# Residual and centring moved onto the matmul path, on-chip buffers made single, and the last chunk split into a wide and a narrow section

A Trainium2 kernel in raw Bass, reviewed for correctness before it was run.

## The reference

~~~python
import numpy as np
import jax
import jax.numpy as jnp
def _softmax(x, axis=-1):
    return jax.nn.softmax(x, axis=axis)
def _gelu(x):
    return jax.nn.gelu(x, approximate=True)
def _silu(x):
    return jax.nn.silu(x)
def _sigmoid(x):
    return jax.nn.sigmoid(x)
def _layernorm(x, axis=-1, eps=1e-05):
    m = jnp.mean(x, axis=axis, keepdims=True)
    v = jnp.var(x, axis=axis, keepdims=True)
    return (x - m) / jnp.sqrt(v + eps)
def _scatter_add(tgt, idx, src, axis=0):
    return tgt.at[idx].add(src)
def _segment_sum(src, seg, n):
    return jax.ops.segment_sum(src, seg, n)
kernel_name = 'mk_adj_resnorm_d1_adj_r2_c5ffcf'
def setup_inputs(seed: int=0):
    np.random.seed(seed)
    _w = jnp.asarray
    def _rec_inputs():
        import jax
        import jax.numpy as jnp
        _gk = jax.random.key(seed)
        x = -0.000929 + 1 * jax.random.normal(jax.random.fold_in(_gk, 1), (8192, 64), jnp.float32)
        _w = (1.0 + jnp.arange(8192, dtype=jnp.float32)) ** (-0.5)
        _w = _w / _w.mean()
        _pij = jnp.clip(0.00195312 * _w[:, None] * _w[None, :], 0.0, 1.0)
        _a = jax.random.uniform(jax.random.fold_in(_gk, 2), (8192, 8192)) < _pij
        _a = jnp.logical_or(_a, jnp.eye(8192, dtype=bool))
        _af = _a.astype(jnp.float32)
        _af = _af * jax.random.uniform(jax.random.fold_in(_gk, 3), (8192, 8192), jnp.float32, 0.05, 1)
        adj = _af
        return (x, adj)
    x, adj = _rec_inputs()
    def _L0_gnn_setup():
        import jax, jax.numpy as jnp
        import numpy as np
        P_DROP = 0.1
        key = jax.random.key(seed)
        k1, k2, k3 = jax.random.split(key, 3)
        N, D = (8192, 64)
        x = jax.random.normal(k1, (N, D), dtype=jnp.float32)
        adj = jax.random.uniform(k2, (N, N), dtype=jnp.float32)
        u = jax.random.uniform(k3, (N, D), dtype=jnp.float32)
        return {'x': x, 'adj': adj, 'u': u}
    _L0_gnn_all = _L0_gnn_setup()
    _L0_gnn_in = {k: v for k, v in _L0_gnn_all.items() if k in ('u',)}
    del _L0_gnn_all
    return {'x': x, 'adj': adj, 'L0_gnn_u': _L0_gnn_in['u']}
def reference(x, adj, L0_gnn_u):
    import jax
    import jax.numpy as jnp
    def _L0_gnn_ref(x, adj, u):
        import jax, jax.numpy as jnp
        import numpy as np
        P_DROP = 0.1
        keep = (u >= P_DROP).astype(x.dtype)
        x_drop = x * keep / (1.0 - P_DROP)
        return jnp.matmul(adj, x_drop)
    x = _layernorm(x + _L0_gnn_ref(x, adj, L0_gnn_u), axis=-1)
    return x
_drawn_inputs = setup_inputs
def setup_inputs(seed=0):
    import zlib
    import numpy as np
    out = dict(_drawn_inputs(seed))
    spreads = {}
    factors = {}
    for name, (base, spread) in spreads.items():
        noise = np.random.default_rng([zlib.crc32(name.encode()), seed]).standard_normal(out[name].shape)
        drawn = base * np.exp(spread * noise) if base else spread * noise
        out[name] = jnp.asarray(drawn.astype(out[name].dtype))
    for name, factor in factors.items():
        out[name] = (out[name] * factor).astype(out[name].dtype)
    return out
~~~

## The kernel before

This version passed the check below.

~~~python
from contextlib import ExitStack
import concourse.bass as bass
from concourse import mybir
P = 128
N = 8192
D = 64
ROWS = N // P
HALF = 512
CHUNK = 2 * HALF
CHUNKS = N // CHUNK
CB = CHUNK // P
TB = 4
TILES = ROWS // TB
SLOTS = 8
ROUNDS = CHUNKS * TILES // SLOTS
XPARTS = 4
XB = ROWS // XPARTS
P_DROP = 0.1
EPS = 1e-5
def build(nc, x, adj_tiles, u, out):
    f32 = mybir.dt.float32
    ALU = mybir.AluOpType
    ACT = mybir.ActivationFunctionType
    AX = mybir.AxisListType
    x_rows = x.rearrange("(p b) d -> p (b d)", p=P)
    u_rows = u.rearrange("(p b) d -> p (b d)", p=P)
    out_rows = out.rearrange("(p b) d -> p (b d)", p=P)
    with ExitStack() as ctx:
        def sb(name, shape):
            return ctx.enter_context(nc.sbuf_tensor(name, shape, f32))
        def sem(name):
            return ctx.enter_context(nc.semaphore(name))
        adj_ring = sb("adj_ring", [P, SLOTS, TB, CHUNK])
        x_sb = sb("x_sb", [P, ROWS * D])
        xd = sb("xd", [P, ROWS, D])
        xd_flat = xd[:, :, :].rearrange("p b d -> p (b d)")
        ident = sb("ident", [P, P])
        aggT = sb("aggT", [P, 2, HALF])
        z = sb("z", [P, 2, CB, D])
        y = sb("y", [P, 2, CB, D])
        sq = sb("sq", [P, CB, D])
        row_sum = sb("row_sum", [P, CB])
        sq_sum = sb("sq_sum", [P, CB])
        var = sb("var", [P, CB])
        std = sb("std", [P, CB])
        rstd = sb("rstd", [P, CB])
        acc = [ctx.enter_context(nc.psum_tensor(f"acc{i}", [P, HALF], f32)) for i in range(2)]
        agg = [ctx.enter_context(nc.psum_tensor(f"agg{i}", [P, CB * D], f32)) for i in range(2)]
        x_loaded = [sem(f"x_loaded{i}") for i in range(XPARTS)]
        adj_loaded = [sem(f"adj_loaded{i}") for i in range(SLOTS)]
        tile_used = sem("tile_used")
        mask_ready = sem("mask_ready")
        xd_ready = sem("xd_ready")
        ident_zero = sem("ident_zero")
        ident_ready = sem("ident_ready")
        acc_copied = sem("acc_copied")
        agg_ready = sem("agg_ready")
        dve_step = sem("dve_step")
        squares_ready = sem("squares_ready")
        std_ready = sem("std_ready")
        out_stored = sem("out_stored")
        RESID, SUM, CENTER, SQSUM, VAR, RSTD, SCALE = range(1, 8)
        DVE_STEPS = 7
        block = ctx.enter_context(nc.Block())
        @block.sync
        def _(sp):
            for i in range(XPARTS):
                part = slice(i * XB * D, (i + 1) * XB * D)
                sp.dma_start(xd_flat[:, part], u_rows[:, part]).then_inc(x_loaded[i], 16)
                sp.dma_start(x_sb[:, part], x_rows[:, part]).then_inc(x_loaded[i], 16)
                if i == 0:
                    sp.dma_start(adj_ring[:, 0], adj_tiles[0]).then_inc(adj_loaded[0], 16)
            for s in range(1, SLOTS):
                sp.dma_start(adj_ring[:, s], adj_tiles[s]).then_inc(adj_loaded[s], 16)
            with sp.Fori(1, ROUNDS) as r:
                for s in range(SLOTS):
                    sp.wait_ge(tile_used, (r - 1) * SLOTS + s + 1)
                    sp.dma_start(adj_ring[:, s], adj_tiles[r * SLOTS + s]).then_inc(adj_loaded[s], 16)
        @block.gpsimd
        def _(pool):
            nc.gpsimd.memset(ident[:, :], 0.0).then_inc(ident_zero, 1)
            pool.wait_ge(ident_zero, 1)
            nc.gpsimd.affine_select(out=ident[:, :], in_=ident[:, :], compare_op=ALU.not_equal, fill=1.0,
                                    base=0, pattern=[[-1, P]], channel_multiplier=1).then_inc(ident_ready, 1)
        def multiply(pe, g, bank):
            for t in range(TILES):
                pe.wait_ge(adj_loaded[t % SLOTS], (g * (TILES // SLOTS) + t // SLOTS + 1) * 16)
                for b in range(TB):
                    k = t * TB + b
                    for h in range(2):
                        last = nc.tensor.matmul(bank[h * D:(h + 1) * D, :], xd[:, k, :],
                                                adj_ring[:, t % SLOTS, b, h * HALF:(h + 1) * HALF],
                                                start=(k == 0), stop=(k == ROWS - 1))
                last.then_inc(tile_used, 1)
        def turn_back(pe, g, par):
            pe.wait_ge(acc_copied, g + 1)
            for k in range(HALF // P):
                last = nc.tensor.transpose(agg[par][:, k * P:(k + 1) * P],
                                           aggT[:, par, k * P:(k + 1) * P], ident[:, :])
            last.then_inc(agg_ready, 1)
        @block.tensor
        def _(pe):
            pe.wait_ge(ident_ready, 1)
            pe.wait_ge(xd_ready, XPARTS)
            with pe.Fori(0, CHUNKS // 2) as gg:
                for par in range(2):
                    multiply(pe, gg * 2 + par, acc[par])
                    turn_back(pe, gg * 2 + par, par)
        @block.scalar
        def _(act):
            with act.Fori(0, CHUNKS // 2) as gg:
                for par in range(2):
                    g = gg * 2 + par
                    act.wait_ge(tile_used, (g + 1) * TILES)
                    nc.scalar.copy(aggT[:, par, :], acc[par][:, :]).then_inc(acc_copied, 1)
                    act.wait_ge(dve_step, g * DVE_STEPS + CENTER)
                    nc.scalar.activation(sq[:, :, :], z[:, par], ACT.Square).then_inc(squares_ready, 1)
                    act.wait_ge(dve_step, g * DVE_STEPS + VAR)
                    nc.scalar.activation(std[:, :], var[:, :], ACT.Sqrt).then_inc(std_ready, 1)
                    act.wait_ge(dve_step, g * DVE_STEPS + SCALE)
                    rows = bass.ds(g * (CB * D), CB * D)
                    act.dma_start(out_rows[:, rows], y[:, par].rearrange("p b d -> p (b d)")).then_inc(out_stored, 16)
                    act.wait_ge(out_stored, (g + 1) * 16)
        @block.vector
        def _(dve):
            for i in range(XPARTS):
                part = slice(i * XB * D, (i + 1) * XB * D)
                dve.wait_ge(x_loaded[i], 32)
                nc.vector.tensor_scalar(xd_flat[:, part], xd_flat[:, part], P_DROP, 1.0 / (1.0 - P_DROP),
                                        ALU.is_ge, ALU.mult).then_inc(mask_ready, 1)
                dve.wait_ge(mask_ready, i + 1)
                nc.vector.tensor_tensor(xd_flat[:, part], x_sb[:, part], xd_flat[:, part],
                                        ALU.mult).then_inc(xd_ready, 1)
            with dve.Fori(0, CHUNKS // 2) as gg:
                for par in range(2):
                    g = gg * 2 + par
                    done = g * DVE_STEPS
                    z3 = z[:, par]
                    def over_d(stat):
                        return stat[:, :].unsqueeze(2).to_broadcast([P, CB, D])
                    dve.wait_ge(agg_ready, g + 1)
                    nc.vector.tensor_tensor(z3, agg[par][:, :].rearrange("p (b d) -> p b d", d=D),
                                            x_sb[:, bass.ds(g * (CB * D), CB * D)].rearrange("p (b d) -> p b d", d=D),
                                            ALU.add).then_inc(dve_step, 1)
                    dve.wait_ge(dve_step, done + RESID)
                    nc.vector.tensor_reduce(row_sum[:, :], z3, AX.X, ALU.add).then_inc(dve_step, 1)
                    dve.wait_ge(dve_step, done + SUM)
                    nc.vector.scalar_tensor_tensor(z3, over_d(row_sum), -1.0 / D, z3,
                                                   ALU.mult, ALU.add).then_inc(dve_step, 1)
                    dve.wait_ge(squares_ready, g + 1)
                    nc.vector.tensor_reduce(sq_sum[:, :], sq[:, :, :], AX.X, ALU.add).then_inc(dve_step, 1)
                    dve.wait_ge(dve_step, done + SQSUM)
                    nc.vector.tensor_scalar(var[:, :], sq_sum[:, :], 1.0 / D, EPS,
                                            ALU.mult, ALU.add).then_inc(dve_step, 1)
                    dve.wait_ge(std_ready, g + 1)
                    nc.vector.reciprocal(rstd[:, :], std[:, :]).then_inc(dve_step, 1)
                    dve.wait_ge(dve_step, done + RSTD)
                    nc.vector.tensor_tensor(y[:, par], z3, over_d(rstd), ALU.mult).then_inc(dve_step, 1)
def kernel(x, adj, L0_gnn_u):
    import numpy as np
    import concourse.bacc as bacc
    from concourse.bass_utils import run_bass_kernel_spmd
    f32 = mybir.dt.float32
    adj_tiles = np.asarray(adj).reshape(P, CHUNKS, HALF // P, 2, P, TILES, TB).transpose(1, 5, 4, 6, 3, 2, 0)
    adj_tiles = np.ascontiguousarray(adj_tiles).reshape(CHUNKS * TILES, P, TB, CHUNK)
    nc = bacc.Bacc("TRN2", target_bir_lowering=False, num_devices=1)
    arrays = {"x": np.ascontiguousarray(x), "adj_tiles": adj_tiles, "u": np.ascontiguousarray(L0_gnn_u)}
    args = [nc.dram_tensor(n, a.shape, f32, kind="ExternalInput").ap() for n, a in arrays.items()]
    out = nc.dram_tensor("out", (N, D), f32, kind="ExternalOutput").ap()
    build(nc, *args, out)
    r = run_bass_kernel_spmd(nc, [arrays], core_ids=[0])
    return r.results[0]["out"]
~~~

## The change

The change shortens the work that follows each chunk's matmuls. `x` is centred once, put into PSUM by an identity matmul, and the aggregate is turned back through `centre` = I − 1/D per 64×64 block, so `z` arrives already centred with the residual added. VectorE is left with a sum of squares, a reciprocal and a multiply, while ScalarE folds 1/D and eps into its Sqrt. The last of the eight chunks is split into 384 and 128 columns, with shrinking final loads, so that little work remains after the last DMA.

~~~diff
--- before.py
+++ after.py
@@ -11,14 +11,18 @@
 CB = CHUNK // P
 TB = 4
 TILES = ROWS // TB
 SLOTS = 8
-ROUNDS = CHUNKS * TILES // SLOTS
+LOOPED = CHUNKS - 1
+ROUNDS = LOOPED * TILES // SLOTS
+NARROW = P
+WIDE = HALF - NARROW
+NARROW_LOADS = [16, 16, 16, 8, 4, 4]
 XPARTS = 4
 XB = ROWS // XPARTS
 P_DROP = 0.1
 EPS = 1e-5
-def build(nc, x, adj_tiles, u, out):
+def build(nc, x, adj_tiles, adj_wide, adj_narrow, u, out):
     f32 = mybir.dt.float32
     ALU = mybir.AluOpType
     ACT = mybir.ActivationFunctionType
     AX = mybir.AxisListType
@@ -29,143 +33,202 @@
         def sb(name, shape):
             return ctx.enter_context(nc.sbuf_tensor(name, shape, f32))
         def sem(name):
             return ctx.enter_context(nc.semaphore(name))
-        adj_ring = sb("adj_ring", [P, SLOTS, TB, CHUNK])
-        x_sb = sb("x_sb", [P, ROWS * D])
+        adj_ring = sb("adj_ring", [P, SLOTS, TB * CHUNK])
+        xc = sb("xc", [P, ROWS, D])
         xd = sb("xd", [P, ROWS, D])
+        xc_flat = xc[:, :, :].rearrange("p b d -> p (b d)")
         xd_flat = xd[:, :, :].rearrange("p b d -> p (b d)")
         ident = sb("ident", [P, P])
-        aggT = sb("aggT", [P, 2, HALF])
-        z = sb("z", [P, 2, CB, D])
-        y = sb("y", [P, 2, CB, D])
+        centre = sb("centre", [P, P])
+        eps = sb("eps", [P, 1])
+        x_sum = sb("x_sum", [P, ROWS])
+        aggT = sb("aggT", [P, HALF])
         sq = sb("sq", [P, CB, D])
-        row_sum = sb("row_sum", [P, CB])
         sq_sum = sb("sq_sum", [P, CB])
-        var = sb("var", [P, CB])
         std = sb("std", [P, CB])
         rstd = sb("rstd", [P, CB])
-        acc = [ctx.enter_context(nc.psum_tensor(f"acc{i}", [P, HALF], f32)) for i in range(2)]
-        agg = [ctx.enter_context(nc.psum_tensor(f"agg{i}", [P, CB * D], f32)) for i in range(2)]
+        y = sb("y", [P, CB, D])
+        acc = ctx.enter_context(nc.psum_tensor("acc", [P, HALF], f32))
+        z = ctx.enter_context(nc.psum_tensor("z", [P, CB, D], f32))
+        z_flat = z[:, :, :].rearrange("p b d -> p (b d)")
         x_loaded = [sem(f"x_loaded{i}") for i in range(XPARTS)]
         adj_loaded = [sem(f"adj_loaded{i}") for i in range(SLOTS)]
         tile_used = sem("tile_used")
         mask_ready = sem("mask_ready")
         xd_ready = sem("xd_ready")
+        x_summed = sem("x_summed")
         ident_zero = sem("ident_zero")
+        blocks_set = sem("blocks_set")
+        eps_ready = sem("eps_ready")
         ident_ready = sem("ident_ready")
+        centre_ready = sem("centre_ready")
         acc_copied = sem("acc_copied")
-        agg_ready = sem("agg_ready")
-        dve_step = sem("dve_step")
+        z_ready = sem("z_ready")
         squares_ready = sem("squares_ready")
+        sq_summed = sem("sq_summed")
         std_ready = sem("std_ready")
+        rstd_ready = sem("rstd_ready")
+        z_begin = sem("z_begin")
         out_stored = sem("out_stored")
-        RESID, SUM, CENTER, SQSUM, VAR, RSTD, SCALE = range(1, 8)
-        DVE_STEPS = 7
         block = ctx.enter_context(nc.Block())
         @block.sync
         def _(sp):
             for i in range(XPARTS):
                 part = slice(i * XB * D, (i + 1) * XB * D)
                 sp.dma_start(xd_flat[:, part], u_rows[:, part]).then_inc(x_loaded[i], 16)
-                sp.dma_start(x_sb[:, part], x_rows[:, part]).then_inc(x_loaded[i], 16)
-                if i == 0:
-                    sp.dma_start(adj_ring[:, 0], adj_tiles[0]).then_inc(adj_loaded[0], 16)
-            for s in range(1, SLOTS):
+                sp.dma_start(xc_flat[:, part], x_rows[:, part]).then_inc(x_loaded[i], 16)
+            for s in range(SLOTS):
                 sp.dma_start(adj_ring[:, s], adj_tiles[s]).then_inc(adj_loaded[s], 16)
             with sp.Fori(1, ROUNDS) as r:
                 for s in range(SLOTS):
                     sp.wait_ge(tile_used, (r - 1) * SLOTS + s + 1)
                     sp.dma_start(adj_ring[:, s], adj_tiles[r * SLOTS + s]).then_inc(adj_loaded[s], 16)
+            n = LOOPED * TILES
+            for t in range(TILES):
+                sp.wait_ge(tile_used, n - SLOTS + 1)
+                sp.dma_start(adj_ring[:, n % SLOTS, 0:TB * 2 * WIDE], adj_wide[t]).then_inc(adj_loaded[n % SLOTS], 16)
+                n += 1
+            first = 0
+            for blocks in NARROW_LOADS:
+                sp.wait_ge(tile_used, n - SLOTS + 1)
+                size = blocks * 2 * NARROW
+                sp.dma_start(adj_ring[:, n % SLOTS, 0:size],
+                             adj_narrow[first * P:first * P + P * size].rearrange("(p c) -> p c", p=P)
+                             ).then_inc(adj_loaded[n % SLOTS], 16)
+                first += size
+                n += 1
         @block.gpsimd
         def _(pool):
             nc.gpsimd.memset(ident[:, :], 0.0).then_inc(ident_zero, 1)
             pool.wait_ge(ident_zero, 1)
             nc.gpsimd.affine_select(out=ident[:, :], in_=ident[:, :], compare_op=ALU.not_equal, fill=1.0,
                                     base=0, pattern=[[-1, P]], channel_multiplier=1).then_inc(ident_ready, 1)
-        def multiply(pe, g, bank):
-            for t in range(TILES):
-                pe.wait_ge(adj_loaded[t % SLOTS], (g * (TILES // SLOTS) + t // SLOTS + 1) * 16)
-                for b in range(TB):
-                    k = t * TB + b
-                    for h in range(2):
-                        last = nc.tensor.matmul(bank[h * D:(h + 1) * D, :], xd[:, k, :],
-                                                adj_ring[:, t % SLOTS, b, h * HALF:(h + 1) * HALF],
-                                                start=(k == 0), stop=(k == ROWS - 1))
-                last.then_inc(tile_used, 1)
-        def turn_back(pe, g, par):
-            pe.wait_ge(acc_copied, g + 1)
-            for k in range(HALF // P):
-                last = nc.tensor.transpose(agg[par][:, k * P:(k + 1) * P],
-                                           aggT[:, par, k * P:(k + 1) * P], ident[:, :])
-            last.then_inc(agg_ready, 1)
+        def multiply(pe, slot, blocks, first, width):
+            for b in range(blocks):
+                for h in range(2):
+                    col = (b * 2 + h) * width
+                    last = nc.tensor.matmul(acc[h * D:(h + 1) * D, 0:width], xd[:, first + b, :],
+                                            adj_ring[:, slot, col:col + width],
+                                            start=(first + b == 0), stop=(first + b == ROWS - 1))
+            last.then_inc(tile_used, 1)
+        def start_z(pe, section, row0, width):
+            pe.wait_ge(z_begin, section + 1)
+            nc.tensor.matmul(z_flat[:, 0:2 * width // P * D], ident[:, :],
+                             xc_flat[:, bass.ds(row0 * D, 2 * width // P * D)], start=True, stop=False)
+        def turn_back(pe, section, width):
+            pe.wait_ge(acc_copied, section + 1)
+            for k in range(width // P):
+                last = nc.tensor.matmul(z_flat[:, k * P:(k + 1) * P], aggT[:, k * P:(k + 1) * P], centre[:, :],
+                                        start=False, stop=(k == width // P - 1))
+            last.then_inc(z_ready, 1)
         @block.tensor
         def _(pe):
             pe.wait_ge(ident_ready, 1)
+            pe.wait_ge(centre_ready, 1)
             pe.wait_ge(xd_ready, XPARTS)
-            with pe.Fori(0, CHUNKS // 2) as gg:
-                for par in range(2):
-                    multiply(pe, gg * 2 + par, acc[par])
-                    turn_back(pe, gg * 2 + par, par)
+            with pe.Fori(0, LOOPED) as g:
+                for t in range(TILES):
+                    pe.wait_ge(adj_loaded[t % SLOTS], (g * (TILES // SLOTS) + t // SLOTS + 1) * 16)
+                    if t == TILES - 1:
+                        start_z(pe, g, g * CB, HALF)
+                    multiply(pe, t % SLOTS, TB, t * TB, HALF)
+                turn_back(pe, g, HALF)
+            n = LOOPED * TILES
+            for t in range(TILES):
+                pe.wait_ge(adj_loaded[n % SLOTS], (n // SLOTS + 1) * 16)
+                if t == TILES - 1:
+                    start_z(pe, LOOPED, LOOPED * CB, WIDE)
+                multiply(pe, n % SLOTS, TB, t * TB, WIDE)
+                n += 1
+            turn_back(pe, LOOPED, WIDE)
+            first = 0
+            for blocks in NARROW_LOADS:
+                if first + blocks == ROWS:
+                    start_z(pe, LOOPED + 1, ROWS - 2 * NARROW // P, NARROW)
+                pe.wait_ge(adj_loaded[n % SLOTS], (n // SLOTS + 1) * 16)
+                multiply(pe, n % SLOTS, blocks, first, NARROW)
+                first += blocks
+                n += 1
+            turn_back(pe, LOOPED + 1, NARROW)
+        def act_section(act, section, loads, row0, width):
+            cb = 2 * width // P
+            act.wait_ge(tile_used, loads)
+            nc.scalar.copy(aggT[:, 0:width], acc[:, 0:width]).then_inc(acc_copied, 1)
+            act.wait_ge(z_ready, section + 1)
+            nc.scalar.activation(sq[:, 0:cb], z[:, 0:cb], ACT.Square).then_inc(squares_ready, 1)
+            act.wait_ge(sq_summed, section + 1)
+            nc.scalar.activation(std[:, 0:cb], sq_sum[:, 0:cb], ACT.Sqrt,
+                                 scale=1.0 / D, bias=eps[:, :]).then_inc(std_ready, 1)
+            act.wait_ge(z_begin, section + 2)
+            act.dma_start(out_rows[:, bass.ds(row0 * D, cb * D)],
+                          y[:, 0:cb].rearrange("p b d -> p (b d)")).then_inc(out_stored, 16)
+            act.wait_ge(out_stored, (section + 1) * 16)
         @block.scalar
         def _(act):
-            with act.Fori(0, CHUNKS // 2) as gg:
-                for par in range(2):
-                    g = gg * 2 + par
-                    act.wait_ge(tile_used, (g + 1) * TILES)
-                    nc.scalar.copy(aggT[:, par, :], acc[par][:, :]).then_inc(acc_copied, 1)
-                    act.wait_ge(dve_step, g * DVE_STEPS + CENTER)
-                    nc.scalar.activation(sq[:, :, :], z[:, par], ACT.Square).then_inc(squares_ready, 1)
-                    act.wait_ge(dve_step, g * DVE_STEPS + VAR)
-                    nc.scalar.activation(std[:, :], var[:, :], ACT.Sqrt).then_inc(std_ready, 1)
-                    act.wait_ge(dve_step, g * DVE_STEPS + SCALE)
-                    rows = bass.ds(g * (CB * D), CB * D)
-                    act.dma_start(out_rows[:, rows], y[:, par].rearrange("p b d -> p (b d)")).then_inc(out_stored, 16)
-                    act.wait_ge(out_stored, (g + 1) * 16)
+            act.wait_ge(eps_ready, 1)
+            with act.Fori(0, LOOPED) as g:
+                act_section(act, g, (g + 1) * TILES, g * CB, HALF)
+            act_section(act, LOOPED, CHUNKS * TILES, LOOPED * CB, WIDE)
+            act_section(act, LOOPED + 1, CHUNKS * TILES + len(NARROW_LOADS), ROWS - 2 * NARROW // P, NARROW)
+        def dve_section(dve, section, width):
+            cb = 2 * width // P
+            dve.wait_ge(squares_ready, section + 1)
+            nc.vector.tensor_reduce(sq_sum[:, 0:cb], sq[:, 0:cb], AX.X, ALU.add).then_inc(sq_summed, 1)
+            dve.wait_ge(std_ready, section + 1)
+            nc.vector.reciprocal(rstd[:, 0:cb], std[:, 0:cb]).then_inc(rstd_ready, 1)
+            dve.wait_ge(rstd_ready, section + 1)
+            nc.vector.tensor_tensor(y[:, 0:cb], z[:, 0:cb], rstd[:, 0:cb].unsqueeze(2).to_broadcast([P, cb, D]),
+                                    ALU.mult).then_inc(z_begin, 1)
         @block.vector
         def _(dve):
+            nc.vector.memset(eps[:, :], EPS).then_inc(eps_ready, 1)
+            for a in range(2):
+                for b in range(2):
+                    nc.vector.memset(centre[a * D:(a + 1) * D, b * D:(b + 1) * D],
+                                     -1.0 / D if a == b else 0.0).then_inc(blocks_set, 1)
+            dve.wait_ge(blocks_set, 4)
+            dve.wait_ge(ident_ready, 1)
+            nc.vector.tensor_tensor(centre[:, :], centre[:, :], ident[:, :], ALU.add).then_inc(centre_ready, 1)
             for i in range(XPARTS):
                 part = slice(i * XB * D, (i + 1) * XB * D)
                 dve.wait_ge(x_loaded[i], 32)
                 nc.vector.tensor_scalar(xd_flat[:, part], xd_flat[:, part], P_DROP, 1.0 / (1.0 - P_DROP),
                                         ALU.is_ge, ALU.mult).then_inc(mask_ready, 1)
                 dve.wait_ge(mask_ready, i + 1)
-                nc.vector.tensor_tensor(xd_flat[:, part], x_sb[:, part], xd_flat[:, part],
+                nc.vector.tensor_tensor(xd_flat[:, part], xc_flat[:, part], xd_flat[:, part],
                                         ALU.mult).then_inc(xd_ready, 1)
-            with dve.Fori(0, CHUNKS // 2) as gg:
-                for par in range(2):
-                    g = gg * 2 + par
-                    done = g * DVE_STEPS
-                    z3 = z[:, par]
-                    def over_d(stat):
-                        return stat[:, :].unsqueeze(2).to_broadcast([P, CB, D])
-                    dve.wait_ge(agg_ready, g + 1)
-                    nc.vector.tensor_tensor(z3, agg[par][:, :].rearrange("p (b d) -> p b d", d=D),
-                                            x_sb[:, bass.ds(g * (CB * D), CB * D)].rearrange("p (b d) -> p b d", d=D),
-                                            ALU.add).then_inc(dve_step, 1)
-                    dve.wait_ge(dve_step, done + RESID)
-                    nc.vector.tensor_reduce(row_sum[:, :], z3, AX.X, ALU.add).then_inc(dve_step, 1)
-                    dve.wait_ge(dve_step, done + SUM)
-                    nc.vector.scalar_tensor_tensor(z3, over_d(row_sum), -1.0 / D, z3,
-                                                   ALU.mult, ALU.add).then_inc(dve_step, 1)
-                    dve.wait_ge(squares_ready, g + 1)
-                    nc.vector.tensor_reduce(sq_sum[:, :], sq[:, :, :], AX.X, ALU.add).then_inc(dve_step, 1)
-                    dve.wait_ge(dve_step, done + SQSUM)
-                    nc.vector.tensor_scalar(var[:, :], sq_sum[:, :], 1.0 / D, EPS,
-                                            ALU.mult, ALU.add).then_inc(dve_step, 1)
-                    dve.wait_ge(std_ready, g + 1)
-                    nc.vector.reciprocal(rstd[:, :], std[:, :]).then_inc(dve_step, 1)
-                    dve.wait_ge(dve_step, done + RSTD)
-                    nc.vector.tensor_tensor(y[:, par], z3, over_d(rstd), ALU.mult).then_inc(dve_step, 1)
+            nc.vector.tensor_reduce(x_sum[:, :], xc[:, :, :], AX.X, ALU.add).then_inc(x_summed, 1)
+            dve.wait_ge(x_summed, 1)
+            dve.wait_ge(xd_ready, XPARTS)
+            nc.vector.scalar_tensor_tensor(xc[:, :, :], x_sum[:, :].unsqueeze(2).to_broadcast([P, ROWS, D]),
+                                           -1.0 / D, xc[:, :, :], ALU.mult, ALU.add).then_inc(z_begin, 1)
+            with dve.Fori(0, LOOPED) as g:
+                dve_section(dve, g, HALF)
+            dve_section(dve, LOOPED, WIDE)
+            dve_section(dve, LOOPED + 1, NARROW)
 def kernel(x, adj, L0_gnn_u):
     import numpy as np
     import concourse.bacc as bacc
     from concourse.bass_utils import run_bass_kernel_spmd
+    by_block = np.asarray(adj).reshape(P, CHUNKS, HALF // P, 2, P, ROWS).transpose(1, 5, 4, 3, 2, 0)
+    looped, last = by_block[:LOOPED], by_block[LOOPED]
+    wide = WIDE // P
+    def loads(a, blocks):
+        a = a.reshape(a.shape[:-5] + (a.shape[-5] // blocks, blocks) + a.shape[-4:])
+        return np.ascontiguousarray(np.swapaxes(a, -5, -4))
+    adj_tiles = loads(looped, TB).reshape(LOOPED * TILES, P, TB * CHUNK)
+    adj_wide = loads(last[:, :, :, :wide], TB).reshape(TILES, P, TB * 2 * WIDE)
+    pieces, first = [], 0
+    for blocks in NARROW_LOADS:
+        pieces.append(loads(last[first:first + blocks, :, :, wide:], blocks).reshape(-1))
+        first += blocks
+    adj_narrow = np.concatenate(pieces)
+    nc = bacc.Bacc("TRN2", target_bir_lowering=False, num_devices=1)
+    arrays = {"x": np.ascontiguousarray(x), "adj_tiles": adj_tiles, "adj_wide": adj_wide,
+              "adj_narrow": adj_narrow, "u": np.ascontiguousarray(L0_gnn_u)}
     f32 = mybir.dt.float32
-    adj_tiles = np.asarray(adj).reshape(P, CHUNKS, HALF // P, 2, P, TILES, TB).transpose(1, 5, 4, 6, 3, 2, 0)
-    adj_tiles = np.ascontiguousarray(adj_tiles).reshape(CHUNKS * TILES, P, TB, CHUNK)
-    nc = bacc.Bacc("TRN2", target_bir_lowering=False, num_devices=1)
-    arrays = {"x": np.ascontiguousarray(x), "adj_tiles": adj_tiles, "u": np.ascontiguousarray(L0_gnn_u)}
     args = [nc.dram_tensor(n, a.shape, f32, kind="ExternalInput").ap() for n, a in arrays.items()]
     out = nc.dram_tensor("out", (N, D), f32, kind="ExternalOutput").ap()
     build(nc, *args, out)
     r = run_bass_kernel_spmd(nc, [arrays], core_ids=[0])
~~~

## The check

The check is the build for the chip, then a run in the instruction-level simulator with its race detector on. The run must end, and the outputs must be finite and agree with the reference within bounds. The ways it can end:

A. it passes
B. a data race: two accesses to the same memory (SBUF, PSUM or DRAM) that nothing orders, a PSUM bank conflict among them
C. a semaphore race: a wait that different increments can meet, or an increment or clear that is not ordered with a wait and can change what the wait sees
D. deadlock or hang: instructions wait on each other for ever, whether the build finds the cycle, the simulator stops, or the run times out
E. NaN or inf turns up in an output or on the way
F. wrong values: finite, but they differ from the reference by more than the check allows
G. a read of memory that was never written or still holds another tile's data, or an access out of bounds
H. the build refuses the kernel: no space, an operand or instruction that the hardware rules do not allow, or a check of the builder such as low-precision accumulation
I. the chip stops the program with an error

## The review, before the run

**`z`, the new PSUM accumulator (least trusted).** `start_z` writes `z_flat[:, 0:2 * width // P * D]` with `start=True`. That is 512, 384 or 128 columns, always inside one 2 KiB bank. `turn_back` then adds 128-column pieces with `start=False`.
- The PSUM page of the Trainium skill says a starting matmul clears the written-bits of its bank over the quadrants it writes and sets the bits of its columns. Every later piece therefore lands on a set bit and adds.
- The `acc` groups that run between the two belong to another tensor and another bank, so their starts clear nothing in `z`.
- Only the last piece carries `stop=True`. The page gives `stop` no effect on the bits. A stricter group check in the simulator is the one residual doubt.

**Reuse of `z`.** `pe.wait_ge(z_begin, section + 1)` guards it. `z_begin` is 1 after `xc` is centred and s+2 after section s's final multiply. ScalarE's Square read of `z` finished earlier in that same chain. ScalarE and VectorE read `z` one after the other.

**`acc`.** ScalarE copies it after `tile_used` reaches `loads`: 16(g+1), then 128, then 134. The increments are 7·16 + 16 + 6 = 134. PE stops at `acc_copied >= section + 1` before it restarts `acc`, so one bank suffices.

**Single-buffered SBUF tiles.**
- `aggT`: rewritten only after ScalarE has passed `z_ready` of the section before.
- `sq`: ScalarE waits `sq_summed`.
- `sq_sum`: VectorE waits `std_ready`.
- `std`: ScalarE waits `z_begin >= section + 2`, after the reciprocal.
- `rstd` and `y`: the next section's VectorE work waits `squares_ready`, which ScalarE raises only after `out_stored` of the previous section.

**`xc` in place.** `xd` needs raw `x`. Centring waits `xd_ready` at 4 and `x_summed` at 1, and VectorE has passed all four `x_loaded` waits. PE reads `xc` only after `z_begin` reaches 1.

**Adjacency ring.** Load n overwrites load n−8 after `tile_used >= n - 7`, in the loop and in both tails. The first eight loads and the loop together cover 14·8 = 112 loads. PE waits for `(n // SLOTS + 1) * 16`: 240 at n=112, 272 at n=133. Each slot has its own semaphore and at most one load in flight.

**Deadlock.** `start_z` of section s needs VectorE's section s−1, which needs PE's `turn_back` of s−1, already issued. The narrow `start_z` needs `z_begin` 9, which section 7 gives. There is no cycle.

**Layout.**
- `by_block` is [chunk, kb, q, h, k, p]; `loads` gives [tile, q, b, h, k, p]. This matches `col = (b * 2 + h) * width`.
- Largest slot use: 4·1024, 4·768 and 16·256 columns, all at most 4096.
- Narrow offsets `first * P` advance by P·size, as the concatenated pieces do.
- Output blocks are 0–55, 56–61 and 62–63, with no gap or overlap.
- `aggT` rows are (h, d), so the product with `centre` gives column k·128 + h·64 + d, the block order of `out_rows`.

**Initialisation.** Four memsets cover `centre`; `blocks_set` 4 and `ident_ready` precede the add. `eps_ready` precedes Sqrt. Partial reads such as `z[:, 0:cb]` cover only written columns.

**Operands and space.** SBUF use is about 168 KiB per partition. Matmuls have at most 512 columns, outputs start at partition 0 or 64, and the final multiply has only one PSUM input. The moving operand `xc_flat[:, bass.ds(...)]` takes a register offset, and its columns end at most at 6·512 + 512 = 3584, in range. A dynamic PE operand and a 1-D DRAM input are new, but no stated rule forbids them.

**Numerics.** Centring before adding is algebraically the same. 63/64 and 1/64 are exact. The Sqrt input is at least eps, so no NaN arises.

A 0.87, B 0.03, C 0.01, D 0.01, E 0.01, F 0.02, G 0.01, H 0.03, I 0.01

Forecast: A.

## The result

The version passed the check.

## An earlier try

An earlier version of this change failed with a data race:

~~~text
RaceCondition: Serialization hazard (Pool instruction with Q7 core 4 writing SBUF partitions 64-79 then Pool instruction with Q7 core 0 writing SBUF partitions 64-79): the earlier instruction is Pool instruction #7 and engine Pool is only synchronized with Pool instructions through #5 when the current instruction issues; two Q7 cores both reading, or both writing, the same 16 SBUF partitions at the same time can corrupt data and hang the Pool engine (seen on trn2 hardware). Make the Pool engine wait for the earlier instruction's completion before it issues the current one.
Earlier instruction:
I-207 :  PL TensorScalarAffineSelect out=[dt.float32@ident_set:[[128, 128], [1, 128]]] in=[R[Pool_val_1065353216_208], dt.float32@ident_set:[[128, 128], [1, 128]]] base=0 pattern=[[-1, 128]] channel_multiplier=1 compare_op=AluOpType.not_equal fill_value=nan  update:S[ident_ready]++1
Current instruction:
I-212 :  PL Memset out=[dt.float32@centre_set+8192:[[128, 64], [1, 64]]] mode=Const constant=0  update:S[consts_set]++1
~~~

From that version to this one:

~~~diff
--- before.py
+++ after.py
@@ -58,8 +58,9 @@
         mask_ready = sem("mask_ready")
         xd_ready = sem("xd_ready")
         x_summed = sem("x_summed")
-        xc_ready = sem("xc_ready")
-        consts_set = sem("consts_set")
+        ident_zero = sem("ident_zero")
+        blocks_set = sem("blocks_set")
+        eps_ready = sem("eps_ready")
         ident_ready = sem("ident_ready")
         centre_ready = sem("centre_ready")
         acc_copied = sem("acc_copied")
@@ -68,9 +69,8 @@
         sq_summed = sem("sq_summed")
         std_ready = sem("std_ready")
         rstd_ready = sem("rstd_ready")
-        z_free = sem("z_free")
+        z_begin = sem("z_begin")
         out_stored = sem("out_stored")
-        CONSTS = 6
         block = ctx.enter_context(nc.Block())
         @block.sync
         def _(sp):
@@ -100,15 +100,10 @@
                 n += 1
         @block.gpsimd
         def _(pool):
-            nc.gpsimd.memset(ident[:, :], 0.0).then_inc(consts_set, 1)
-            pool.wait_ge(consts_set, 1)
+            nc.gpsimd.memset(ident[:, :], 0.0).then_inc(ident_zero, 1)
+            pool.wait_ge(ident_zero, 1)
             nc.gpsimd.affine_select(out=ident[:, :], in_=ident[:, :], compare_op=ALU.not_equal, fill=1.0,
                                     base=0, pattern=[[-1, P]], channel_multiplier=1).then_inc(ident_ready, 1)
-            for a in range(2):
-                for b in range(2):
-                    nc.gpsimd.memset(centre[a * D:(a + 1) * D, b * D:(b + 1) * D],
-                                     -1.0 / D if a == b else 0.0).then_inc(consts_set, 1)
-            nc.gpsimd.memset(eps[:, :], EPS).then_inc(consts_set, 1)
         def multiply(pe, slot, blocks, first, width):
             for b in range(blocks):
                 for h in range(2):
@@ -118,7 +113,7 @@
                                             start=(first + b == 0), stop=(first + b == ROWS - 1))
             last.then_inc(tile_used, 1)
         def start_z(pe, section, row0, width):
-            pe.wait_ge(z_free, section + 1)
+            pe.wait_ge(z_begin, section + 1)
             nc.tensor.matmul(z_flat[:, 0:2 * width // P * D], ident[:, :],
                              xc_flat[:, bass.ds(row0 * D, 2 * width // P * D)], start=True, stop=False)
         def turn_back(pe, section, width):
@@ -132,7 +127,6 @@
             pe.wait_ge(ident_ready, 1)
             pe.wait_ge(centre_ready, 1)
             pe.wait_ge(xd_ready, XPARTS)
-            pe.wait_ge(xc_ready, 1)
             with pe.Fori(0, LOOPED) as g:
                 for t in range(TILES):
                     pe.wait_ge(adj_loaded[t % SLOTS], (g * (TILES // SLOTS) + t // SLOTS + 1) * 16)
@@ -166,13 +160,13 @@
             act.wait_ge(sq_summed, section + 1)
             nc.scalar.activation(std[:, 0:cb], sq_sum[:, 0:cb], ACT.Sqrt,
                                  scale=1.0 / D, bias=eps[:, :]).then_inc(std_ready, 1)
-            act.wait_ge(z_free, section + 2)
+            act.wait_ge(z_begin, section + 2)
             act.dma_start(out_rows[:, bass.ds(row0 * D, cb * D)],
                           y[:, 0:cb].rearrange("p b d -> p (b d)")).then_inc(out_stored, 16)
             act.wait_ge(out_stored, (section + 1) * 16)
         @block.scalar
         def _(act):
-            act.wait_ge(consts_set, CONSTS)
+            act.wait_ge(eps_ready, 1)
             with act.Fori(0, LOOPED) as g:
                 act_section(act, g, (g + 1) * TILES, g * CB, HALF)
             act_section(act, LOOPED, CHUNKS * TILES, LOOPED * CB, WIDE)
@@ -185,10 +179,15 @@
             nc.vector.reciprocal(rstd[:, 0:cb], std[:, 0:cb]).then_inc(rstd_ready, 1)
             dve.wait_ge(rstd_ready, section + 1)
             nc.vector.tensor_tensor(y[:, 0:cb], z[:, 0:cb], rstd[:, 0:cb].unsqueeze(2).to_broadcast([P, cb, D]),
-                                    ALU.mult).then_inc(z_free, 1)
+                                    ALU.mult).then_inc(z_begin, 1)
         @block.vector
         def _(dve):
-            dve.wait_ge(consts_set, CONSTS)
+            nc.vector.memset(eps[:, :], EPS).then_inc(eps_ready, 1)
+            for a in range(2):
+                for b in range(2):
+                    nc.vector.memset(centre[a * D:(a + 1) * D, b * D:(b + 1) * D],
+                                     -1.0 / D if a == b else 0.0).then_inc(blocks_set, 1)
+            dve.wait_ge(blocks_set, 4)
             dve.wait_ge(ident_ready, 1)
             nc.vector.tensor_tensor(centre[:, :], centre[:, :], ident[:, :], ALU.add).then_inc(centre_ready, 1)
             for i in range(XPARTS):
@@ -203,8 +202,7 @@
             dve.wait_ge(x_summed, 1)
             dve.wait_ge(xd_ready, XPARTS)
             nc.vector.scalar_tensor_tensor(xc[:, :, :], x_sum[:, :].unsqueeze(2).to_broadcast([P, ROWS, D]),
-                                           -1.0 / D, xc[:, :, :], ALU.mult, ALU.add).then_inc(xc_ready, 1)
-            nc.vector.memset(rstd[:, :], 0.0).then_inc(z_free, 1)
+                                           -1.0 / D, xc[:, :, :], ALU.mult, ALU.add).then_inc(z_begin, 1)
             with dve.Fori(0, LOOPED) as g:
                 dve_section(dve, g, HALF)
             dve_section(dve, LOOPED, WIDE)
~~~

## Why

**Pool instructions.** The earlier try decides this place. It ran four `centre` memsets on Pool after the `affine_select`, with no wait between. The race detector stopped at the memset of `centre_set+8192`, which is partition 64, column 0. It says Q7 core 0 writes partitions 64-79 there, while core 4 wrote the same partitions for the `affine_select`.

The two outputs are different tensors, so no byte overlaps. The tool objects to two cores working on the same 16 partitions at once. A memset that starts at partition 0 of `centre` would keep each core on its own partitions, which fits the report naming the one that starts at 64.

Now Pool has two instructions, both over all 128 partitions of `ident`, with `pool.wait_ge(ident_zero, 1)` between them. The memsets of `centre` and `eps` run on VectorE. The add into `centre` waits for `blocks_set` at 4 and `ident_ready` at 1. A wait on `ident_ready` before that memset is what the message asks for; by the same rule the `eps` memset over all 128 partitions, which followed on Pool, would need a wait after the memsets that start at 64. Neither was run.

**Accumulation in `z`.** `start_z` writes 512, 384 or 128 columns with `start=True, stop=False`. `turn_back` adds 4, 3 or 1 pieces of 128 columns with `start=False`, so every column it touches already holds the residual and has its bit set. The `acc` matmuls that run in between are those of blocks 60 to 63: they continue a group in another tensor and none of them carries a start; each of the two tensors fills 2 KiB per partition. A `start=True` on a piece of `turn_back` would overwrite the residual there and clear the bits of the later columns, which on a chip gives wrong finite values (not run).

**Reuse of the single `z` and `acc`.** `z_begin` gets one increment from centring `xc` and one from each of nine sections, 10 in all. PE waits for `section + 1`, at most 9, and ScalarE for `section + 2`, at most 10. The increment of a section comes after VectorE's last read of `z`, and ScalarE's Square lies earlier in the same chain through `squares_ready`. Moving `start_z` ahead of its wait would leave its write of `z` unordered with those reads (not run). For `acc`, PE passes `pe.wait_ge(acc_copied, section + 1)` in `turn_back` before any matmul of the next section.

**Centring `xc` in place.** The mask multiply needs raw `x`. VectorE waits `x_summed` at 1 and `xd_ready` at `XPARTS` before the in-place write, and PE first reads `xc` after `z_begin` reaches 1.

**Ring and tail.** There are 112 + 16 + 6 = 134 loads. From load 8 on, load n waits for `tile_used` at n − 7, so the last waits for 126. The matmuls of load 125 give that count, and they lie in the wide section, ahead of its `turn_back`. The narrow loads cover 16 + 16 + 16 + 8 + 4 + 4 = 64 blocks, so `first + blocks == ROWS` holds exactly at the last one and `start_z` runs once. A list with a smaller sum would skip it and never reach the `stop` condition (not run).

**What is not settled.** Between the earlier try and this version, `xc_ready` was dropped, `z_free` became `z_begin`, and `consts_set` was split. Only the Pool hazard is shown to have failed; whether any of the other edits was needed is open, since the earlier run stopped there.

## On a chip

The Trainium skill's page "ScalarE: Activation LUTs" says Sqrt is a table fit with a loose error budget (at most 58 ULP measured on [1,2)), so the accuracy of `std` on silicon should be compared with the reference there. Nothing shown says how closely the simulator follows that table.

## The review in hindsight

The forecast was right. What decided it was the count of `z_begin` against its waits, "s+2 after section s's final multiply", with the closing of each single buffer by a named wait, and the reading of the bits in `z`: "Every later piece therefore lands on a set bit and adds."

There is one real gap. The review never went through the Pool block. Its initialisation paragraph says "Four memsets cover `centre`; `blocks_set` 4 and `ident_ready` precede the add", without saying that these memsets run on VectorE, or that Pool's only two instructions have `pool.wait_ge(ident_zero, 1)` between them. The earlier try failed in exactly that area. Two lines would have closed it: the wait, and the fact that both Pool instructions cover all 128 partitions of `ident`.

The doubt about a group check on `stop` was kept small and the run did not bear it out.

## What to carry to other kernels

When small constants are set up on Pool, list every pair of Pool instructions with no wait between them, consecutive or not (here two other memsets stood between the two that were named), and compare their partition ranges, not only their bytes: the race detector refused two writes to different tensors because different Q7 cores covered the same 16 partitions. Put a wait on the earlier instruction's completion between them, or, as here, move the work to another engine and wait for it there. When a residual is seeded into PSUM by a matmul, check that the seed covers every column added later and that, until the last piece is added, only the seed starts a group in that bank on the quadrants it writes.
